# A change to a kernel

A Trainium2 kernel in Tile for eight cores. Each change is traced through the code before it is run; then its result is given, and at the end why.

## The inputs

From the reference program:

~~~python
kernel_name = 'mk_recurrent_d1_jaxref_r4_e9a0b2'
~~~

The reference program's inputs, by name, type and shape, before any split over the cores:

~~~text
L0_attn_x: bfloat16 [4, 1024, 256]
L0_attn_W_in: bfloat16 [8, 1024, 256]
L0_attn_conv_w: bfloat16 [8, 512, 4]
L0_attn_conv_b: bfloat16 [8, 512]
L0_attn_W_x: bfloat16 [8, 48, 512]
L0_attn_W_dt: bfloat16 [8, 512, 16]
L0_attn_b_dt: bfloat16 [8, 512]
L0_attn_A_log: bfloat16 [8, 512, 16]
L0_attn_D_par: bfloat16 [8, 512]
L0_attn_W_out: bfloat16 [8, 256, 512]
L0_ffn_Wr: bfloat16 [256, 8]
L0_ffn_W1: bfloat16 [8, 256, 1024]
L0_ffn_b1: bfloat16 [8, 1024]
L0_ffn_W2: bfloat16 [8, 1024, 256]
L0_ffn_b2: bfloat16 [8, 256]
~~~

## The kernel

This version passes the check below.

~~~python
from collections import deque
from contextlib import ExitStack
from concourse import mybir, bass
from concourse.libnrt import get_dma_mask_from_physical, logical_to_physical_core_id, PhysicalAddress
from concourse.masks import make_identity
BF = mybir.dt.bfloat16
F = mybir.dt.float32
ACT = mybir.ActivationFunctionType
OP = mybir.AluOpType
POOL = mybir.EngineType.Pool
DEPTH, T, TC, NCH = 8, 1024, 512, 2
NS = 16
FMAX = 3.4028234663852886e38
LIM = 1048576.0
XLIM = 1e24
MANUAL = {mybir.EngineType.Activation, mybir.EngineType.PE, mybir.EngineType.DVE}
def input_shard_spec():
    row = ("core_a", "core_b")
    return {
        "L0_attn_x": (row, None, None),
        "L0_attn_conv_w": (None, "hbm", None),
        "L0_attn_conv_b": (None, "hbm"),
        "L0_attn_W_dt": (None, "hbm", None),
        "L0_attn_b_dt": (None, "hbm"),
        "L0_attn_A_log": (None, "hbm", None),
        "L0_attn_D_par": (None, "hbm"),
    }
def kernel(tc, ins, outs):
    nc = tc.nc
    V, S, G, PE, SY = nc.vector, nc.scalar, nc.gpsimd, nc.tensor, nc.sync
    I = {k[3:]: v for k, v in ins.items()}
    I = {k.replace("attn_", "").replace("ffn_", ""): v for k, v in I.items()}
    out = outs[0]
    hs = SY.partition_id() % 2
    hv = V.partition_id() % 2
    with ExitStack() as st:
        cst = st.enter_context(tc.sbuf_pool(name="cst", bufs=1))
        dram = st.enter_context(tc.tile_pool(name="dr", bufs=1, space=bass.MemoryType.DRAM))
        ps = st.enter_context(tc.psum_pool(name="ps", bufs=3))
        psb = st.enter_context(tc.psum_pool(name="psb", bufs=3))
        psy = st.enter_context(tc.psum_pool(name="psy", bufs=1))
        def cl_tile(shape, dt, name):
            return ps.tile(shape, dt, name=name, tag="cl")
        idb = cst.tile([128, 128], BF, name="idb")
        make_identity(nc, idb[:])
        idf = cst.tile([128, 128], F, name="idf")
        make_identity(nc, idf[:])
        onec = cst.tile([128, 1], BF, name="onec")
        V.memset(onec[:], 1.0)
        ones = cst.tile([1, 128], BF, name="ones")
        V.memset(ones[:], 1.0)
        pown = cst.tile([1, NCH, TC], F, name="pown")
        ppar = cst.tile([1, NCH, TC], F, name="ppar")
        x32 = cst.tile([128, 2, T], F, name="x32")
        xb = cst.tile([128, 2, 3 + T], BF, name="xb")
        xto = cst.tile([128, 4, 256], BF, name="xto")
        gate = cst.tile([128, 4, 256], BF, name="gate")
        acc = cst.tile([128, 4, 256], F, name="acc")
        xob = cst.tile([128, 2, 4, 128], BF, name="xob")
        oh = cst.tile([128, 4, 8], F, name="oh")
        b1c = cst.tile([128, 8, 8], F, name="b1c")
        ur = cst.tile([128, NCH, 2, TC], BF, name="ur")
        yr = cst.tile([128, NCH, 2, TC], BF, name="yr")
        dB_d = [dram.tile([128 * 8193], BF, name=f"dB_d{i}") for i in range(2)]
        C_d = [dram.tile([16, TC], BF, name=f"C_d{i}") for i in range(2)]
        every = cst.tile([128, 8, 512], BF, name="every")
        every0 = dram.tile([8, 128, 512], BF, name="every0")
        def full(d, r):
            return d[0:128 * r].rearrange("(k r) -> k r", r=r)
        def diag(d, r):
            return d[:].rearrange("(k r) -> k r", r=r + 1)[:, 0:r].rearrange("k (n m) -> k n m", m=128)[:, :, 0]
        rt = st.enter_context(tc.sbuf_pool(name="rt", bufs=1))
        wt = st.enter_context(tc.sbuf_pool(name="wt", bufs=2))
        w1p = st.enter_context(tc.sbuf_pool(name="w1p", bufs=1))
        wt3 = st.enter_context(tc.sbuf_pool(name="wt3", bufs=3))
        cc = st.enter_context(tc.collective(replica_groups=[list(range(8))], shared_outs=[ur[:], yr[:], every[:], every0[:], ppar[:]], sems=8))
        def exchange(dst, src, sem):
            for arm in tc.SwitchCoreId([POOL], n=128):
                pd = logical_to_physical_core_id(arm.logical ^ 1, 0, trn_type="TRN2")
                mask = get_dma_mask_from_physical(arm.pa.phys, pd)
                pa = PhysicalAddress.from_phys(pd)
                cc.remote_dma(dst, src, remote_sem=sem, pid=pa.pnc, routing_id=pa.rid, dma_engine_mask=mask)
            cc.wait_inc(sem, bin(mask).count("1"), acquire=[dst])
        def prep_load(l):
            wi = w1p.tile([128, 4, 256], BF, name="wi")
            for j in range(2):
                SY.dma_start(wi[:, j, :], I["W_in"][l, bass.ds(hs * 256 + j * 128, 128), :])
                SY.dma_start(wi[:, 2 + j, :], I["W_in"][l, bass.ds(hs * 256 + 512 + j * 128, 128), :])
            cw = w1p.tile([128, 2, 4], BF, name="cw")
            SY.dma_start(cw[:], I["conv_w"][l].rearrange("(b p) r -> p b r", p=128))
            al = w1p.tile([128, 2, 16], BF, name="al")
            SY.dma_start(al[:], I["A_log"][l].rearrange("(b p) r -> p b r", p=128))
            vec = w1p.tile([128, 3, 2], BF, name="vec")
            for j, nm in enumerate(("conv_b", "b_dt", "D_par")):
                SY.dma_start(vec[:, j, :], I[nm][l].rearrange("(b p) -> p b", p=128))
            wd = w1p.tile([128, 2, 16], BF, name="wd")
            SY.dma_start(wd[:], I["W_dt"][l].rearrange("(b p) r -> p b r", p=128))
            wo = w1p.tile([128, 2, 2, 256], BF, name="wo")
            wx = w1p.tile([48, 2, 256], BF, name="wx")
            for s in range(2):
                off = hs * 256 if s == 0 else hs * (-256) + 256
                SY.dma_start(wx[:, s, :], I["W_x"][l, :, bass.ds(off, 256)])
                for db in range(2):
                    SY.dma_start(wo[:, db, s, :], I["W_out"][l, db * 128:(db + 1) * 128, bass.ds(off, 256)])
            return wi, cw, al, vec, wd, wo, wx
        def prep(l, W, loads):
            wi, cw, al, vec, wd, wo, wx = loads
            bias = wt.tile([128, 2, 2], F, name="bias")
            G.tensor_copy(bias[:], vec[:, 0:2, :])
            W["bias"] = bias
            dcw = w1p.tile([128, 8, 128], BF, name="dcw")
            for b in range(2):
                G.tensor_tensor(dcw[:, 4 * b:4 * b + 4], idb[:].unsqueeze(1).to_broadcast([128, 4, 128]), cw[:, b, :].unsqueeze(2).to_broadcast([128, 4, 128]), OP.mult)
            A = wt.tile([128, 2, NS], F, name="A")
            S.activation(A[:], al[:], ACT.Exp)
            G.tensor_scalar(A[:], A[:], -1.0, None, OP.mult)
            W["A"] = A
            dD = wt3.tile([128, 2, 128], BF, name="dD")
            G.tensor_tensor(dD[:], idb[:].unsqueeze(1).to_broadcast([128, 2, 128]), vec[:, 2, :].unsqueeze(2).to_broadcast([128, 2, 128]), OP.mult)
            W["dD"] = dD
            yield 1
            wxt = wt.tile([128, 4, 49], BF, name="wxt")
            V.memset(wxt[:, :, 48:49], 1.0)
            p = cl_tile([128, 4, 48], BF, "p_wx")
            for q in range(4):
                PE.transpose(p[:, q, :], wx[:, q // 2, (q % 2) * 128:(q % 2 + 1) * 128], idb[0:48, 0:48])
            S.activation(wxt[:, :, 0:48], p[:], ACT.Copy)
            W["wxt"] = wxt
            yield 1
            wdt = wt.tile([16, 2, 128], BF, name="wdt")
            p = cl_tile([16, 2, 128], BF, "p_wd")
            for cb in range(2):
                PE.transpose(p[:, cb, :], wd[:, cb, :], idb[:])
            S.activation(wdt[:], p[:], ACT.Copy)
            W["wdt"] = wdt
            yield 1
            wz = wt.tile([128, 2, 2, 128], BF, name="wz")
            p = cl_tile([128, 2, 2, 128], BF, "p_wz")
            for db in range(2):
                for cb in range(2):
                    PE.transpose(p[:, db, cb, :], wi[:, 2 + cb, db * 128:(db + 1) * 128], idb[:])
            S.activation(wz[:], p[:], ACT.Copy)
            W["wz"] = wz
            yield 1
            wk = wt.tile([128, 2, 2, 4, 128], BF, name="wk")
            for db in range(2):
                for cb in range(2):
                    p = cl_tile([128, 4, 128], F, "p_wk")
                    for k in range(4):
                        PE.matmul(p[:, k, :], wi[:, cb, db * 128:(db + 1) * 128], dcw[:, cb * 4 + k, :], start=True, stop=True)
                    S.activation(wk[:, db, cb], p[:], ACT.Copy)
                    yield 1
            W["wk"] = wk
            wot = wt3.tile([128, 4, 2, 128], BF, name="wot")
            p = cl_tile([128, 4, 2, 128], BF, "p_wo")
            for q in range(4):
                for db in range(2):
                    PE.transpose(p[:, q, db, :], wo[:, db, q // 2, (q % 2) * 128:(q % 2 + 1) * 128], idb[:])
                if q == 1:
                    yield 1
            S.activation(wot[:], p[:], ACT.Copy)
            W["wot"] = wot
            yield 1
        def router():
            xo32 = rt.tile([128, 2, 4, 128], F, name="xo32")
            for db in range(2):
                V.tensor_copy(xo32[:, db].rearrange("p (c b) k -> p c b k", b=2), x32[:, db, :].rearrange("p (c h k b) -> p c h b k", h=2, k=128, b=2)[:, :, bass.ds(hv, 1), :, :].squeeze(2))
            G.tensor_copy(xob[:], xo32[:])
            wr32 = rt.tile([128, 2, 8], F, name="wr32")
            V.tensor_copy(wr32[:], wr[:])
            pl = cl_tile([128, 4, 8], F, "pl")
            for c in range(4):
                for db in range(2):
                    PE.matmul(pl[:, c, :], xo32[:, db, c, :], wr32[:, db, :], start=(db == 0), stop=(db == 1))
            lg = rt.tile([128, 4, 8], F, name="lg")
            V.tensor_copy(lg[:], pl[:])
            mx = rt.tile([128, 4], F, name="mx")
            V.reduce_max(mx[:], lg[:], axis=mybir.AxisListType.X)
            mxb = mx[:].unsqueeze(2).to_broadcast([128, 4, 8])
            yield 1
            sh = rt.tile([128, 4, 8], F, name="sh")
            V.tensor_tensor(sh[:], lg[:], mxb, OP.subtract)
            S.activation(sh[:], sh[:], ACT.Exp)
            sm = rt.tile([128, 4], F, name="sm")
            V.reduce_sum(sm[:], sh[:], axis=mybir.AxisListType.X)
            pm = rt.tile([128, 4], F, name="pm")
            V.reciprocal(pm[:], sm[:])
            rank = rt.tile([128, 4, 8], F, name="rank")
            for e in range(8):
                V.memset(rank[:, :, e], float(8 - e))
            V.tensor_tensor(oh[:], lg[:], mxb, OP.is_ge)
            V.tensor_tensor(oh[:], oh[:], rank[:], OP.mult)
            V.reduce_max(mx[:], oh[:], axis=mybir.AxisListType.X)
            V.tensor_tensor(oh[:], oh[:], mxb, OP.is_equal)
            V.tensor_tensor(oh[:], oh[:], pm[:].unsqueeze(2).to_broadcast([128, 4, 8]), OP.mult)
            yield 1
            pb = cl_tile([128, 8, 8], BF, "pb")
            for fb in range(8):
                PE.transpose(pb[:, fb, :], b1r[:, fb * 128:(fb + 1) * 128], idb[0:8, 0:8])
            V.tensor_copy(b1c[:], pb[:])
            yield 1
        with ExitStack() as s1:
            p1 = s1.enter_context(tc.sbuf_pool(name="p1", bufs=1))
            xt = p1.tile([128, 8, 256], BF, name="xt")
            for q in range(2):
                SY.dma_start(xt[:, 4 * q:4 * q + 4, :], I["x"][0].rearrange("(t p) d -> p t d", p=128)[:, 4 * q:4 * q + 4, :])
            loads0 = prep_load(0)
            for c in range(NCH):
                SY.dma_start(xto[:, 2 * c:2 * c + 2, :], I["x"][0, bass.ds(hs * 256 + c * TC, 256), :].rearrange("(p b) d -> p b d", b=2))
            wr = rt.tile([128, 2, 8], BF, name="wr")
            SY.dma_start(wr[:], I["Wr"][:, :].rearrange("(b p) e -> p b e", p=128))
            b1r = rt.tile([8, 1024], BF, name="b1r")
            SY.dma_start(b1r[:], I["b1"][:, :])
            z = p1.tile([128, 4096], BF, name="zeros")
            G.memset(z[:], 0.0)
            for d in dB_d:
                for hh in range(2):
                    SY.dma_start(full(d, 8192)[:, hh * 4096:(hh + 1) * 4096], z[:])
            st6 = p1.tile([128, 8, 6], F, name="st6")
            mv = p1.tile([128, 8, 2], F, name="mv")
            for t in range(8):
                V.bn_stats(st6[:, t, :], xt[:, t, :])
                V.bn_aggr(mv[:, t, :], st6[:, t, :])
            rstd = p1.tile([128, 8], F, name="rstd")
            V.tensor_scalar(rstd[:], mv[:, :, 1], 1e-5, None, OP.add)
            S.activation(rstd[:], rstd[:], ACT.Ln)
            S.activation(rstd[:], rstd[:], ACT.Exp, scale=-0.5)
            xn = p1.tile([128, 8, 256], F, name="xn")
            for t in range(8):
                V.tensor_scalar(xn[:, t, :], xt[:, t, :], mv[:, t, 0:1], rstd[:, t:t + 1], OP.subtract, OP.mult)
            V.memset(xb[:, :, 0:3], 0.0)
            for q in range(2):
                for db in range(2):
                    pt = cl_tile([128, 512], F, "pt")
                    for j in range(4):
                        PE.transpose(pt[:, j * 128:(j + 1) * 128], xn[:, 4 * q + j, db * 128:(db + 1) * 128], idf[:])
                    S.activation(xb[:, db, 3 + q * 512:3 + (q + 1) * 512], pt[:], ACT.Copy)
                    V.tensor_copy(x32[:, db, q * 512:(q + 1) * 512], pt[:])
            Ws = {0: {}}
            for _ in prep(0, Ws[0], loads0):
                pass
        apool = st.enter_context(tc.sbuf_pool(name="apool", bufs=7))
        hpool = st.enter_context(tc.sbuf_pool(name="hpool", bufs=7))
        ctp = st.enter_context(tc.sbuf_pool(name="ctp", bufs=5))
        qp = st.enter_context(tc.sbuf_pool(name="qp", bufs=3))
        cl = st.enter_context(tc.sbuf_pool(name="cl", bufs=2))
        c1 = st.enter_context(tc.sbuf_pool(name="c1", bufs=1))
        def pre(l, c, W, R):
            i = l * NCH + c
            t0 = c * TC
            R["W"] = W
            u = cl.tile([128, 2, TC], BF, name="u")
            px = [cl_tile([128, TC], F, f"px{cb}") for cb in range(2)]
            for db in range(2):
                for cb in range(2):
                    for k in range(4):
                        PE.matmul(px[cb][:], W["wk"][:, db, cb, k, :], xb[:, db, t0 + k:t0 + k + TC], start=(k == 0 and db == 0), stop=(k == 3 and db == 1))
                    if db == 0 or cb == 0:
                        yield 1
            zs = cl.tile([128, 2, TC], BF, name="zs")
            pz = [cl_tile([128, TC], F, f"pz{cb}") for cb in range(2)]
            for cb in range(2):
                S.activation(u[:, cb], px[cb][:], ACT.Silu, bias=W["bias"][:, 0, cb:cb + 1])
            hold[0] = 1
            for cb in range(2):
                for db in range(2):
                    PE.matmul(pz[cb][:], W["wz"][:, db, cb, :], xb[:, db, 3 + t0:3 + t0 + TC], start=(db == 0), stop=(db == 1))
                if cb == 0:
                    yield 3
            for cb in range(2):
                S.activation(zs[:, cb], pz[cb][:], ACT.Silu)
            hold[0] = 0
            yield 2
            V.tensor_scalar(u[:], u[:], LIM, None, OP.min)
            exchange(ur[:, c], u[:], cc.sems[c])
            R["u"], R["zs"] = u, zs
            yield 6
            us = [u[:, 0, :], u[:, 1, :], ur[:, c, 0, :], ur[:, c, 1, :]]
            pd = cl_tile([49, TC], F, "pd")
            for q in range(4):
                PE.matmul(pd[:], W["wxt"][:, q, :], us[q], start=(q == 0), stop=(q == 3))
            xd = cl.tile([49, TC], BF, name="xd")
            R["xd"] = xd
            pbt = cl_tile([128, 4, NS], F, "pbt")
            for kb in range(4):
                for q in range(4):
                    PE.matmul(pbt[:, kb, :], us[q][:, kb * 128:(kb + 1) * 128], W["wxt"][:, q, 16:32], start=(q == 0), stop=(q == 3))
                if kb == 1:
                    yield 1
            V.tensor_scalar(xd[:], pd[:], LIM, -LIM, OP.min, OP.max)
            cd, dd = C_d[i % 2], dB_d[i % 2]
            SY.dma_start(cd[:], xd[32:48, :])
            yield 1
            bt = c1.tile([128, 4, NS], BF, name="bt")
            V.tensor_scalar(bt[:], pbt[:], LIM, -LIM, OP.min, OP.max)
            SY.dma_start(diag(dd, 8192), bt[:].rearrange("p b n -> p (b n)"))
            dl = cl.tile([128, 2, TC], BF, name="dl")
            pdt = [cl_tile([128, TC], F, f"pdt{cb}") for cb in range(2)]
            for cb in range(2):
                PE.matmul(pdt[cb][:], W["wdt"][:, cb, :], xd[0:16, :], start=True, stop=True)
            for cb in range(2):
                S.activation(dl[:, cb], pdt[cb][:], ACT.Softplus, bias=W["bias"][:, 1, cb:cb + 1])
            yield 1
            R["dB"] = []
            R["cb"] = []
            for q in range(4):
                dB = qp.tile([128, 4, 4, 128], BF, name="dB")
                if i == 0 and q == 0:
                    V.tensor_tensor(dB[:], idb[:].unsqueeze(1).unsqueeze(1).to_broadcast([128, 4, 4, 128]), bt[:, :, 0:4].unsqueeze(3).to_broadcast([128, 4, 4, 128]), OP.mult)
                else:
                    SY.dma_start(dB[:], full(dd, 8192).rearrange("p (b n m) -> p b n m", n=16, m=128)[:, :, 4 * q:4 * q + 4, :])
                R["dB"].append(dB)
                ct = qp.tile([128, 4, TC], BF, name="cbt")
                SY.dma_start(ct[:], cd[4 * q:4 * q + 4, :].unsqueeze(0).to_broadcast([128, 4, TC]))
                R["cb"].append(ct)
            yield 6
            du = c1.tile([128, 2, TC], BF, name="du")
            V.tensor_tensor(du[:], dl[:], u[:], OP.mult)
            R["dl"] = dl
            yield 1
            pT = cl_tile([128, 2, 4, 128], BF, "pT")
            for cb in range(2):
                for kb in range(4):
                    PE.transpose(pT[:, cb, kb, :], du[:, cb, kb * 128:(kb + 1) * 128], idb[:])
            duT = cl.tile([128, 2, 4, 128], BF, name="duT")
            S.activation(duT[:], pT[:], ACT.Copy)
            R["duT"] = duT
            yield 1
        def mass(l, c, R):
            xa = c1.tile([49, TC], BF, name="xa")
            S.activation(xa[:], R["xd"][:], ACT.Abs)
            yield 1
            pm_ = cl_tile([1, TC], F, "pmass")
            for cb in range(2):
                PE.matmul(pm_[:], onec[:], R["zs"][:, cb, :], start=(cb == 0), stop=False)
            PE.matmul(pm_[:], onec[0:49], xa[:], start=False, stop=True)
            yield 2
            if l == 0:
                S.activation(pown[:, c, :], pm_[:], ACT.Copy)
            else:
                ms = c1.tile([1, TC], F, name="ms")
                S.activation(ms[:], pm_[:], ACT.Copy)
                G.tensor_tensor(pown[:, c, :], pown[:, c, :], ms[:], OP.add)
            if l == DEPTH - 1:
                exchange(ppar[:, c], pown[:, c], cc.sems[6 + c])
            yield 1
        def post(l, c, R):
            W, py = R["W"], R["py"]
            xf = c1.tile([128, 2, 2, 128], F, name="xf")
            t0 = c * TC
            yg = c1.tile([128, 2, TC], BF, name="yg")
            for cb in range(2):
                V.scalar_tensor_tensor(yg[:, cb], R["zs"][:, cb], LIM, py[:, cb], OP.min, OP.mult)
            exchange(yr[:, c], yg[:], cc.sems[2 + c])
            yield 7
            ys = [yg[:, 0, :], yg[:, 1, :], yr[:, c, 0, :], yr[:, c, 1, :]]
            po = [cl_tile([128, TC], F, f"po{db}") for db in range(2)]
            for db in range(3):
                if db < 2:
                    for q in range(4):
                        PE.matmul(po[db][:], W["wot"][:, q, db, :], ys[q], start=(q == 0), stop=(q == 3))
                if db > 0 and l == DEPTH - 1:
                    own = "p (h k b) -> p h b k"
                    V.tensor_tensor(xf[:, db - 1].unsqueeze(1), po[db - 1][:].rearrange(own, h=2, b=2)[:, bass.ds(hv, 1)], x32[:, db - 1, t0:t0 + TC].rearrange(own, h=2, b=2)[:, bass.ds(hv, 1)], OP.add)
                elif db > 0:
                    V.tensor_tensor(x32[:, db - 1, t0:t0 + TC], po[db - 1][:], x32[:, db - 1, t0:t0 + TC], OP.add)
                    V.tensor_scalar(xb[:, db - 1, 3 + t0:3 + t0 + TC], x32[:, db - 1, t0:t0 + TC], XLIM, -XLIM, OP.min, OP.max)
                yield 1
            if l == DEPTH - 1:
                yield from final(c, xf)
        def moe_load(e):
            w1 = c1.tile([128, 2, 1024], BF, name="w1")
            w2 = c1.tile([128, 8, 256], BF, name="w2")
            b2 = c1.tile([1, 256], BF, name="b2")
            SY.dma_start(w1[:], I["W1"][e].rearrange("(b p) f -> p b f", p=128))
            SY.dma_start(w2[:], I["W2"][e].rearrange("(b p) f -> p b f", p=128))
            SY.dma_start(b2[:], I["b2"][e:e + 1, :])
            return w1, w2, b2
        def moe(e, loads):
            w1, w2, b2 = loads
            h = c1.tile([128, 8, 512], BF, name="h")
            for fb in range(8):
                ph = cl_tile([128, 512], F, "ph")
                for db in range(2):
                    PE.matmul(ph[:], w1[:, db, fb * 128:(fb + 1) * 128], xob[:, db].rearrange("p c k -> p (c k)"), start=(db == 0), stop=(db == 1))
                S.activation(h[:, fb, :], ph[:], ACT.Gelu, bias=b1c[:, fb, e:e + 1])
                hold[0] = 1 if fb < 7 else 0
                yield 1
            for c in range(4):
                po = cl_tile([128, 256], F, "po")
                for fb in range(8):
                    PE.matmul(po[:], h[:, fb, c * 128:(c + 1) * 128], w2[:, fb, :], start=(fb == 0), stop=False)
                    if fb == 3:
                        yield 1
                PE.matmul(po[:], ones[:], b2[:], start=False, stop=True)
                yield 1
                if e == 0:
                    V.tensor_scalar(acc[:, c, :], po[:], oh[:, c, e:e + 1], None, OP.mult)
                else:
                    V.scalar_tensor_tensor(acc[:, c, :], po[:], oh[:, c, e:e + 1], acc[:, c, :], OP.mult, OP.add)
                yield 1
            if e == 7:
                S.activation(gate[:], acc[:], ACT.Silu)
        def keep(c):
            init = 0.0 if c == 0 else pown[:, c - 1, TC - 1:TC]
            V.tensor_tensor_scan(pown[:, c, :], pown[:, c, :], ppar[:, c, :], init, OP.max, OP.max)
            ok = c1.tile([1, 2, 128], BF, name="ok")
            V.tensor_scalar(ok[:].unsqueeze(1), pown[:, c, :].rearrange("p (h k b) -> p h b k", h=2, b=2)[:, bass.ds(hv, 1), :, :], 0.99 * LIM, None, OP.is_lt)
            yield 1
            pk = cl_tile([128, 2], F, "pk")
            for b in range(2):
                PE.matmul(pk[:, b:b + 1], ok[:, b, :], onec[0:1], start=True, stop=True)
            yield 2
            kp = c1.tile([128, 2], F, name="kp")
            V.tensor_copy(kp[:], pk[:])
            for b in range(2):
                V.tensor_scalar(gate[:, 2 * c + b, :], gate[:, 2 * c + b, :], kp[:, b:b + 1], None, OP.mult)
            yield 1
        def final(c, xf):
            t0 = c * TC
            pf = cl_tile([128, 2, 256], F, "pf")
            for b in range(2):
                for db in range(2):
                    PE.transpose(pf[:, b, db * 128:(db + 1) * 128], xf[:, db, b, :], idf[:])
            yield 2
            s = c1.tile([128, 2, 256], F, name="sfin")
            o = c1.tile([128, 2, 256], BF, name="o")
            for b in range(2):
                V.scalar_tensor_tensor(s[:, b], pf[:, b], FMAX, gate[:, 2 * c + b, :], OP.min, OP.mult)
                V.scalar_tensor_tensor(o[:, b], s[:, b], -FMAX, xto[:, 2 * c + b, :], OP.max, OP.add)
            ev = every[:] if c else every0[:].rearrange("r p f -> p r f")
            inc = cc.remote_dma_broadcast_einops(ev, o[:].rearrange("p b d -> p (b d)"), remote_sem=cc.sems[4 + c], repeat="R p f -> S p R f")
            cc.wait_inc(cc.sems[4 + c], inc, acquire=[ev])
            for b in range(4):
                (SY if b % 2 == 0 else S).dma_start(out[b, t0:t0 + TC, :].rearrange("(r p b) d -> p r (b d)", r=2, b=2), ev[:, 2 * b:2 * b + 2])
            yield 1
        hold = [0]
        class Side:
            def __init__(self, *gens):
                self.q, self.wait = deque(gens), 0
            def step(self):
                if self.wait > 0:
                    self.wait -= 1
                    return False
                while self.q:
                    d = next(self.q[0], None)
                    if d is None:
                        self.q.popleft()
                        continue
                    self.wait = d - 1
                    return True
                return False
            def drain(self):
                while self.q:
                    self.wait = 0
                    self.step()
        n = DEPTH * NCH
        LA, LAG, LB, NSTEP = 12, 6, 1, 32
        Rs = {0: {}}
        order = [(q, cb, j) for q in range(4) for cb in range(2) for j in range(4)]
        def emit_exp(i, s):
            R = Rs[i]
            q, cb, j = order[s]
            if j % 2 == 0:
                R.setdefault("a", {})[s // 2] = apool.tile([128, 2, TC], F, name="a")
            S.activation(R["a"][s // 2][:, j % 2, :], R["dl"][:, cb, :], ACT.Exp, scale=R["W"]["A"][:, cb, 4 * q + j:4 * q + j + 1])
        def emit_b(i, s):
            R = Rs[i]
            q, cb, j = order[s]
            bp = psb.tile([128, TC], F, name="bp")
            for kb in range(4):
                PE.matmul(bp[:, kb * 128:(kb + 1) * 128], R["duT"][:, cb, kb, :], R["dB"][q][:, kb, j, :], start=True, stop=True)
            R.setdefault("bs", {})[s] = bp
        def emit_y(i, s):
            R = Rs[i]
            q, cb, j = order[s]
            if s == 0:
                R["py"] = psy.tile([128, 2, TC], F, name="py")
            py = R["py"]
            if q == 0 and j == 0:
                PE.matmul(py[:, cb, :], R["W"]["dD"][:, cb, :], R["u"][:, cb, :], start=True, stop=False)
            PE.matmul(py[:, cb, :], idb[:], R["ct"].pop(s), start=False, stop=(q == 3 and j == 3))
        with tc.manual_schedule(engines=MANUAL):
            Side(pre(0, 0, Ws[0], Rs[0])).drain()
            exp_at, y_q = [0, 0], deque()
            hc = ml = None
            ploads = prep_load(1)
            b_at = [0, 0]
            moe_at = {2 * e + 1: e for e in range(7)} | {14: 7}
            def advance_exp(i, s, most):
                while most > 0:
                    ei, es = exp_at
                    if ei >= n or ei * NSTEP + es > i * NSTEP + s + LA or ei not in Rs or "dl" not in Rs[ei]:
                        return
                    emit_exp(ei, es)
                    es += 1
                    exp_at[:] = [ei, es] if es < NSTEP else [ei + 1, 0]
                    most -= 1
            def advance_b(i, s):
                while b_at[0] * NSTEP + b_at[1] <= i * NSTEP + s + LB:
                    bi, bs = b_at
                    if bi >= n or bi not in Rs or "duT" not in Rs[bi]:
                        return
                    emit_b(bi, bs)
                    bs += 1
                    b_at[:] = [bi, bs] if bs < NSTEP else [bi + 1, 0]
            for i in range(n):
                l, c = divmod(i, NCH)
                chain, fill = [], []
                fill.append(mass(l, c, Rs[i]))
                if i > 0:
                    def late(i=i):
                        yield 2 * LAG
                        while any(a == i - 1 for a, _ in y_q):
                            yield 1
                        yield from post(*divmod(i - 1, NCH), Rs[i - 1])
                    chain.append(late())
                if i == 0:
                    fill.append(router())
                if c == 0 and l + 1 < DEPTH:
                    Ws[l + 1] = {}
                    fill.insert(0, prep(l + 1, Ws[l + 1], ploads))
                elif c == 1 and l + 2 < DEPTH:
                    ploads = prep_load(l + 2)
                if i + 1 in moe_at:
                    ml = moe_load(moe_at[i + 1])
                if i in moe_at:
                    fill.insert(0, moe(moe_at[i], mloads))
                mloads = ml
                if i + 1 < n:
                    ln, cn = divmod(i + 1, NCH)
                    Rs[i + 1] = {}
                    chain.append(pre(ln, cn, Ws[ln], Rs[i + 1]))
                if i == n - 1:
                    fill += [keep(0), keep(1)]
                chain, fill = Side(*chain), Side(*fill)
                if i == 0:
                    chain.wait = fill.wait = 12
                    advance_exp(0, 0, LA)
                new = cl.tile([128, 2, NS], F, name="hc")
                for s in range(NSTEP):
                    q, cb, j = order[s]
                    if not hold[0]:
                        advance_exp(i, s, 3 if s == 0 and i == 0 else 2)
                    while exp_at[0] < i or exp_at[0] == i and exp_at[1] <= s:
                        advance_exp(i, s, 1)
                    if s == NSTEP - 1:
                        chain.drain()
                        fill.drain()
                    R = Rs[i]
                    advance_b(i, s)
                    busy = s < NSTEP - 1 and chain.step()
                    if j % 2 == 0:
                        H = hpool.tile([128, 2, TC], BF, name="H")
                    init = 0.0 if c == 0 else hc[:, cb, 4 * q + j:4 * q + j + 1]
                    V.tensor_tensor_scan(H[:, j % 2, :], R["a"][s // 2][:, j % 2, :], R["bs"].pop(s)[:], init, OP.mult, OP.add)
                    if j % 2 == 1:
                        R["a"].pop(s // 2)
                        if c < NCH - 1:
                            G.tensor_copy(new[:, cb, 4 * q + j - 1:4 * q + j + 1], H[:, :, TC - 1])
                        ct = ctp.tile([128, 2, TC], BF, name="ct")
                        (V if i == n - 1 and s >= NSTEP - 3 else G).tensor_tensor(ct[:], H[:], R["cb"][q][:, j - 1:j + 1, :], OP.mult)
                        R.setdefault("ct", {})
                        for k in range(2):
                            R["ct"][s - 1 + k] = ct[:, k, :]
                            y_q.append((i, s - 1 + k))
                    most = 2
                    while y_q and most > 0:
                        yi, ys_ = y_q[0]
                        if i * NSTEP + s - (yi * NSTEP + ys_) < LAG or (ys_ < 4 and yi == i and s < LAG + 3):
                            break
                        y_q.popleft()
                        emit_y(yi, ys_)
                        most -= 1
                    if s < NSTEP - 1:
                        busy = chain.step() or busy
                        if not busy or s % 3 == 0:
                            fill.step()
                hc = new
            while y_q:
                emit_y(*y_q.popleft())
            Side(post(DEPTH - 1, 1, Rs[n - 1])).drain()
~~~

## The check

Each version is built for the chip and then run in the instruction-level simulator with its race detector on. The run must end, and the outputs must be finite and agree with the reference within bounds. A version can fail by a data race, a semaphore race, a deadlock, NaN or inf, wrong values, a read of memory that it has not written, or a refusal by the build. The simulator fills memory that was never written with NaN and refuses most reads of bytes that still belong to an earlier tile. Tile gives a tile its slot at its first write; tiles of one tag take their slots in the order in which the code first writes them, while other ready work may be reordered; a deadlock over slots is found when the kernel is built. The race detector takes semaphore waits and drains, with what follows from them, as order. Queue order serves between TensorE's matmuls and transposes, except in the row-tile case below; on another engine it does not order a compute instruction's write after an earlier compute instruction's read, whatever the distance. It also counts as data races, when nothing orders them, two engines on one PSUM bank and 32-partition quadrant, reads included; two matmuls from different row tiles of one tiling mode into one bank and quadrant; and two Pool instructions in which different Q7 cores both read or both write the same 16 partitions, the cores being counted from each operand's start partition. A wait on an engine's compute instruction covers its earlier compute instructions. Most reads of SBUF or PSUM bytes last written under another tensor's name are refused, padding included.

## Change 1, to the kernel above

~~~diff
--- before.py
+++ after.py
@@ -13,6 +13,7 @@
 FMAX = 3.4028234663852886e38
 LIM = 1048576.0
 XLIM = 1e24
+BIG, ALOG = 1e20, 41.0
 MANUAL = {mybir.EngineType.Activation, mybir.EngineType.PE, mybir.EngineType.DVE}
 def input_shard_spec():
     row = ("core_a", "core_b")
@@ -37,7 +38,7 @@
         cst = st.enter_context(tc.sbuf_pool(name="cst", bufs=1))
         dram = st.enter_context(tc.tile_pool(name="dr", bufs=1, space=bass.MemoryType.DRAM))
         ps = st.enter_context(tc.psum_pool(name="ps", bufs=3))
-        psb = st.enter_context(tc.psum_pool(name="psb", bufs=3))
+        psb = st.enter_context(tc.psum_pool(name="psb", bufs=2))
         psy = st.enter_context(tc.psum_pool(name="psy", bufs=1))
         def cl_tile(shape, dt, name):
             return ps.tile(shape, dt, name=name, tag="cl")
@@ -54,8 +55,8 @@
         x32 = cst.tile([128, 2, T], F, name="x32")
         xb = cst.tile([128, 2, 3 + T], BF, name="xb")
         xto = cst.tile([128, 4, 256], BF, name="xto")
-        gate = cst.tile([128, 4, 256], BF, name="gate")
-        acc = cst.tile([128, 4, 256], F, name="acc")
+        acc = cst.tile([128, 4, 256], BF, name="acc")
+        gate = acc
         xob = cst.tile([128, 2, 4, 128], BF, name="xob")
         oh = cst.tile([128, 4, 8], F, name="oh")
         b1c = cst.tile([128, 8, 8], F, name="b1c")
@@ -112,7 +113,8 @@
             for b in range(2):
                 G.tensor_tensor(dcw[:, 4 * b:4 * b + 4], idb[:].unsqueeze(1).to_broadcast([128, 4, 128]), cw[:, b, :].unsqueeze(2).to_broadcast([128, 4, 128]), OP.mult)
             A = wt.tile([128, 2, NS], F, name="A")
-            S.activation(A[:], al[:], ACT.Exp)
+            G.tensor_scalar(A[:], al[:], ALOG, -ALOG, OP.min, OP.max)
+            S.activation(A[:], A[:], ACT.Exp)
             G.tensor_scalar(A[:], A[:], -1.0, None, OP.mult)
             W["A"] = A
             dD = wt3.tile([128, 2, 128], BF, name="dD")
@@ -240,9 +242,9 @@
             for _ in prep(0, Ws[0], loads0):
                 pass
         apool = st.enter_context(tc.sbuf_pool(name="apool", bufs=7))
-        hpool = st.enter_context(tc.sbuf_pool(name="hpool", bufs=7))
-        ctp = st.enter_context(tc.sbuf_pool(name="ctp", bufs=5))
-        qp = st.enter_context(tc.sbuf_pool(name="qp", bufs=3))
+        hpool = st.enter_context(tc.sbuf_pool(name="hpool", bufs=4))
+        ctp = st.enter_context(tc.sbuf_pool(name="ctp", bufs=6))
+        qp = st.enter_context(tc.sbuf_pool(name="qp", bufs=4))
         cl = st.enter_context(tc.sbuf_pool(name="cl", bufs=2))
         c1 = st.enter_context(tc.sbuf_pool(name="c1", bufs=1))
         def pre(l, c, W, R):
@@ -305,8 +307,8 @@
             R["cb"] = []
             for q in range(4):
                 dB = qp.tile([128, 4, 4, 128], BF, name="dB")
-                if i == 0 and q == 0:
-                    V.tensor_tensor(dB[:], idb[:].unsqueeze(1).unsqueeze(1).to_broadcast([128, 4, 4, 128]), bt[:, :, 0:4].unsqueeze(3).to_broadcast([128, 4, 4, 128]), OP.mult)
+                if i == 0 and q < 2:
+                    (V if q == 0 else G).tensor_tensor(dB[:], idb[:].unsqueeze(1).unsqueeze(1).to_broadcast([128, 4, 4, 128]), bt[:, :, 4 * q:4 * q + 4].unsqueeze(3).to_broadcast([128, 4, 4, 128]), OP.mult)
                 else:
                     SY.dma_start(dB[:], full(dd, 8192).rearrange("p (b n m) -> p b n m", n=16, m=128)[:, :, 4 * q:4 * q + 4, :])
                 R["dB"].append(dB)
@@ -316,6 +318,13 @@
             yield 6
             du = c1.tile([128, 2, TC], BF, name="du")
             V.tensor_tensor(du[:], dl[:], u[:], OP.mult)
+            if c > 0:
+                a0 = cl.tile([128, 2, NS], F, name="a0")
+                V.tensor_tensor(a0[:], W["A"][:], dl[:, :, 0:1].to_broadcast([128, 2, NS]), OP.mult)
+                S.activation(a0[:], a0[:], ACT.Exp)
+                R["a0"] = a0
+                R["inj"] = cl.tile([128, 2, NS], BF, name="inj")
+            V.memset(dl[:, :, 0:1], BIG)
             R["dl"] = dl
             yield 1
             pT = cl_tile([128, 2, 4, 128], BF, "pT")
@@ -345,12 +354,11 @@
                 exchange(ppar[:, c], pown[:, c], cc.sems[6 + c])
             yield 1
         def post(l, c, R):
-            W, py = R["W"], R["py"]
+            W = R["W"]
             xf = c1.tile([128, 2, 2, 128], F, name="xf")
             t0 = c * TC
-            yg = c1.tile([128, 2, TC], BF, name="yg")
-            for cb in range(2):
-                V.scalar_tensor_tensor(yg[:, cb], R["zs"][:, cb], LIM, py[:, cb], OP.min, OP.mult)
+            emit_yg(l * NCH + c, 1)
+            yg = R["yg"]
             exchange(yr[:, c], yg[:], cc.sems[2 + c])
             yield 7
             ys = [yg[:, 0, :], yg[:, 1, :], yr[:, c, 0, :], yr[:, c, 1, :]]
@@ -455,34 +463,45 @@
                     self.wait = 0
                     self.step()
         n = DEPTH * NCH
-        LA, LAG, LB, NSTEP = 12, 6, 1, 32
+        LA, LAG, LB, NSTEP, NPAIR = 12, 6, 1, 32, 16
         Rs = {0: {}}
-        order = [(q, cb, j) for q in range(4) for cb in range(2) for j in range(4)]
+        order = [(q, cb, j) for cb in range(2) for q in range(4) for j in range(4)]
         def emit_exp(i, s):
             R = Rs[i]
             q, cb, j = order[s]
             if j % 2 == 0:
                 R.setdefault("a", {})[s // 2] = apool.tile([128, 2, TC], F, name="a")
             S.activation(R["a"][s // 2][:, j % 2, :], R["dl"][:, cb, :], ACT.Exp, scale=R["W"]["A"][:, cb, 4 * q + j:4 * q + j + 1])
-        def emit_b(i, s):
+        def emit_b(i, p):
             R = Rs[i]
-            q, cb, j = order[s]
-            bp = psb.tile([128, TC], F, name="bp")
-            for kb in range(4):
-                PE.matmul(bp[:, kb * 128:(kb + 1) * 128], R["duT"][:, cb, kb, :], R["dB"][q][:, kb, j, :], start=True, stop=True)
-            R.setdefault("bs", {})[s] = bp
+            bp = psb.tile([128, 2, TC], F, name="bp")
+            for k in range(2):
+                q, cb, j = order[2 * p + k]
+                for kb in range(4):
+                    carry = kb == 0 and i % NCH > 0
+                    PE.matmul(bp[:, k, kb * 128:(kb + 1) * 128], R["duT"][:, cb, kb, :], R["dB"][q][:, kb, j, :], start=True, stop=not carry)
+                    if carry:
+                        PE.matmul(bp[:, k, 0:1], idb[:], R["inj"][:, cb, 4 * q + j:4 * q + j + 1], start=False, stop=True)
+            R.setdefault("bs", {})[p] = bp
+        def emit_inj(i, cb, hc):
+            R = Rs[i]
+            V.tensor_tensor(R["inj"][:, cb], R["a0"][:, cb], hc[:, cb], OP.mult)
         def emit_y(i, s):
             R = Rs[i]
             q, cb, j = order[s]
-            if s == 0:
-                R["py"] = psy.tile([128, 2, TC], F, name="py")
-            py = R["py"]
             if q == 0 and j == 0:
-                PE.matmul(py[:, cb, :], R["W"]["dD"][:, cb, :], R["u"][:, cb, :], start=True, stop=False)
-            PE.matmul(py[:, cb, :], idb[:], R["ct"].pop(s), start=False, stop=(q == 3 and j == 3))
+                R["py"] = psy.tile([128, TC], F, name="py")
+                PE.matmul(R["py"][:], R["W"]["dD"][:, cb, :], R["u"][:, cb, :], start=True, stop=False)
+            PE.matmul(R["py"][:], idb[:], R["ct"].pop(s), start=False, stop=(q == 3 and j == 3))
+        def emit_yg(i, cb):
+            R = Rs[i]
+            if cb == 0:
+                R["yg"] = cl.tile([128, 2, TC], BF, name="yg")
+            V.scalar_tensor_tensor(R["yg"][:, cb], R["zs"][:, cb], LIM, R["py"][:], OP.min, OP.mult)
+            gated.add((i, cb))
         with tc.manual_schedule(engines=MANUAL):
             Side(pre(0, 0, Ws[0], Rs[0])).drain()
-            exp_at, y_q = [0, 0], deque()
+            exp_at, y_q, gated, late_yg = [0, 0], deque(), set(), []
             hc = ml = None
             ploads = prep_load(1)
             b_at = [0, 0]
@@ -496,14 +515,14 @@
                     es += 1
                     exp_at[:] = [ei, es] if es < NSTEP else [ei + 1, 0]
                     most -= 1
-            def advance_b(i, s):
-                while b_at[0] * NSTEP + b_at[1] <= i * NSTEP + s + LB:
+            def advance_b(i, p):
+                while b_at[0] * NPAIR + b_at[1] <= i * NPAIR + p + LB:
                     bi, bs = b_at
                     if bi >= n or bi not in Rs or "duT" not in Rs[bi]:
                         return
                     emit_b(bi, bs)
                     bs += 1
-                    b_at[:] = [bi, bs] if bs < NSTEP else [bi + 1, 0]
+                    b_at[:] = [bi, bs] if bs < NPAIR else [bi + 1, 0]
             for i in range(n):
                 l, c = divmod(i, NCH)
                 chain, fill = [], []
@@ -542,37 +561,46 @@
                     q, cb, j = order[s]
                     if not hold[0]:
                         advance_exp(i, s, 3 if s == 0 and i == 0 else 2)
-                    while exp_at[0] < i or exp_at[0] == i and exp_at[1] <= s:
-                        advance_exp(i, s, 1)
-                    if s == NSTEP - 1:
-                        chain.drain()
-                        fill.drain()
                     R = Rs[i]
-                    advance_b(i, s)
-                    busy = s < NSTEP - 1 and chain.step()
-                    if j % 2 == 0:
+                    p = s // 2
+                    if s % 2 == 0:
+                        while exp_at[0] < i or exp_at[0] == i and exp_at[1] <= s + 1:
+                            advance_exp(i, s, 1)
+                        if s == 2 and c > 0:
+                            emit_inj(i, 1, hc)
+                        if s == NSTEP - 2:
+                            chain.drain()
+                            fill.drain()
+                            if c + 1 < NCH:
+                                emit_inj(i + 1, 0, new)
+                        advance_b(i, p)
+                        busy = s < NSTEP - 2 and chain.step()
                         H = hpool.tile([128, 2, TC], BF, name="H")
-                    init = 0.0 if c == 0 else hc[:, cb, 4 * q + j:4 * q + j + 1]
-                    V.tensor_tensor_scan(H[:, j % 2, :], R["a"][s // 2][:, j % 2, :], R["bs"].pop(s)[:], init, OP.mult, OP.add)
-                    if j % 2 == 1:
-                        R["a"].pop(s // 2)
+                        flat = "p k t -> p (k t)"
+                        V.tensor_tensor_scan(H[:].rearrange(flat), R["a"].pop(p)[:].rearrange(flat), R["bs"].pop(p)[:].rearrange(flat), 0.0, OP.mult, OP.add)
                         if c < NCH - 1:
-                            G.tensor_copy(new[:, cb, 4 * q + j - 1:4 * q + j + 1], H[:, :, TC - 1])
+                            G.tensor_copy(new[:, cb, 4 * q + j:4 * q + j + 2], H[:, :, TC - 1])
                         ct = ctp.tile([128, 2, TC], BF, name="ct")
-                        (V if i == n - 1 and s >= NSTEP - 3 else G).tensor_tensor(ct[:], H[:], R["cb"][q][:, j - 1:j + 1, :], OP.mult)
-                        R.setdefault("ct", {})
+                        (V if i == n - 1 and s >= NSTEP - 4 else G).tensor_tensor(ct[:], H[:], R["cb"][q][:, j:j + 2, :], OP.mult)
                         for k in range(2):
-                            R["ct"][s - 1 + k] = ct[:, k, :]
-                            y_q.append((i, s - 1 + k))
-                    most = 2
-                    while y_q and most > 0:
-                        yi, ys_ = y_q[0]
-                        if i * NSTEP + s - (yi * NSTEP + ys_) < LAG or (ys_ < 4 and yi == i and s < LAG + 3):
-                            break
-                        y_q.popleft()
-                        emit_y(yi, ys_)
-                        most -= 1
-                    if s < NSTEP - 1:
+                            R.setdefault("ct", {})[s + k] = ct[:, k, :]
+                            y_q.append((i, s + k))
+                        while late_yg:
+                            emit_yg(*late_yg.pop())
+                        most = 4
+                        while y_q and most > 0:
+                            yi, ys_ = y_q[0]
+                            before = (yi, 0) if ys_ == 16 else (yi - 1, 1)
+                            if i * NSTEP + s - (yi * NSTEP + ys_) < LAG - 1 or ys_ % 16 == 0 and before[0] >= 0 and before not in gated:
+                                break
+                            y_q.popleft()
+                            emit_y(yi, ys_)
+                            if ys_ == 15:
+                                late_yg.append((yi, 0))
+                            most -= 1
+                    else:
+                        busy = s < NSTEP - 2 and chain.step()
+                    if s < NSTEP - 2:
                         busy = chain.step() or busy
                         if not busy or s % 3 == 0:
                             fill.step()
~~~

### Trace

1. The diff, hunk by hunk.
 - `BIG, ALOG` added.
 - `psb` goes from 3 to 2 buffers.
 - `acc` becomes BF and `gate` is the same tile.
 - `A` is clamped by G before the Exp.
 - `hpool` 7 to 4, `ctp` 5 to 6, `qp` 3 to 4.
 - At i = 0, `dB` for q = 1 is built by G.
 - `pre` gains `a0`, `inj` and `V.memset(dl[:, :, 0:1], BIG)`.
 - `post` takes `yg` from `emit_yg`; `yg` moves from `c1` to `cl`.
 - `order` puts cb outermost; `bp` holds two steps; a carry matmul is added; `py` shrinks to [128, TC] per cb.
 - The loop works per pair with one flat scan; the drain moves to s = 30; the y loop gains `gated` and `late_yg`.

2. PSUM banks. `ps` has 3 of 2 KiB, `psb` 2 tiles of [128, 2, 512] F at 4 KiB = 4 banks, `psy` 1 bank. The sum is 8 of 8.

3. SBUF, bytes per partition, padded to 32.
 - `cst`: 256+512+32+256+4096+4096+8192+4128+2048+2048+2048+128+256+4096+4096+8192 = 44480.
 - `rt` 6720; `wt` 2×6208 = 12416; `w1p` 7360; `wt3` 7680. Running total 78656.
 - `apool` 28672, `hpool` 8192, `ctp` 12288, `qp` 4×8192 = 32768. Running total 160576.
 - `cl`: u, zs, dl, duT, yg at 2048 each, xd 1024, hc 128, a0 128, inj 64 = 11584, twice 23168. Running total 183744.
 - `c1`: 128+2048+1024+2048+2048+4096+4096+512+8192+512+32+2048+1024 = 27808. Total 211552.
 The Trainium skill page on SBUF gives about 208 KiB usable, so about 1,200 bytes remain. `p1` closes before `apool` opens. It fits, tightly.

4. The reset by `BIG`. Does exp give zero at t = 0? The clamp gives |A| between exp(-41) = 1.6e-18 and exp(41) = 6.4e17. Times 1e20 that is 156 to 6.4e37: below the fp32 maximum, and exp(-156) is below the smallest fp32. So a = 0 at column 0 of each half, and in the flat 1024-column scan column 512 gives 0·state + b. The state is finite, so no 0·inf appears.

5. Who else needs the true `dl` column 0? `du` reads it before the memset, and `a0` too. `R["dl"]` is set after the memset, and `advance_exp` asks for `"dl"`, so every Exp reads the altered column. The memset is a V write after V reads of `dl`. Tile records WAR dependencies and supplies the waits; no critical section encloses these lines.

6. The carry. For c = 1 the first column must be exp(A·dl0)·h + b. `emit_b` writes columns 0:128 with start=True, then `bp[:, k, 0:1]` with `idb` and `inj` with start=False. The Trainium skill page on PSUM says a matmul without first_mm adds where the bit is set; the preceding matmul set it. kb = 1..3 with start=True clear the bank's bits but not data, after column 0 is complete. k = 1 lies in its own bank. All of these are on PE, full rows, in order. The matmul over columns 0:128 has stop=False and the add into `bp[:, k, 0:1]` has stop=True; the same page says last_mm has no observable effect on hardware.

7. Is `inj` written before each read? cb = 0: `emit_inj(i + 1, 0, new)` at s = 30 comes after `chain.drain()`, which ran `pre(i+1)` and so set `a0`, and before `advance_b(i, 15)`, which with LB = 1 emits b(i+1, 0). `new[:, 0]` was filled by pairs 0..7. cb = 1: at s = 2 of the next i, with `hc = new`; the first cb = 1 pair is p = 8, emitted at p = 7. `new[:, 1]` got its last pair at s = 30 of the previous i. Both halves are covered, and c = 0 needs none.

8. `apool`. At s = 2p the Exp reaches step 2p + 12, pair p + 6. Seven slots hold p..p+6, so pair p + 6 takes the slot of p - 1, whose scan has been emitted. The `while` with `<= s + 1` puts both halves before the scan.

9. The single `py` bank. At s = 20, step 15 has distance 5 = LAG - 1, so it is emitted and `late_yg` gets (i, 0). At s = 22 `emit_yg(i, 0)` runs before the y loop, which then emits 16 and 17. Step 31 goes at s = 4 of the next i. `late` yields 12 and two chain steps run per s, so it resumes at step 13, the first at s = 6; no entry of i - 1 is left and `post` calls `emit_yg(i-1, 1)`. That gates y(i, 0), emitted later at s = 6. `R["py"]` is replaced only after its gate. At the end the trailing loop emits the rest, then `post` gates (15, 1).

10. Can slots of `ctp`, `hpool` and `psb` form a cycle? y of pair p is emitted at iteration p + 3, so four ct tiles are outstanding and six exist. ct(p) takes the slot of ct(p-6), whose y lies at p - 3. H(p) needs G done with H(p-4). b(p+1) needs scan p - 1, emitted before. Each wait looks backward in emission order.

11. `qp` with four slots. dB(i+1, q) takes the slot of dB(i, q). b(i, 15) is emitted at p = 14, before b(i+1, 0). The cbt load for q = 3 waits for the G product of pair 15 of i, emitted later, but that load is on SY, outside `MANUAL`, and its first reader is G at pair 6 of i + 1. No manual instruction ahead of pair 15 needs it.

12. `dB` at i = 0, q = 1: G, SBUF operands from partition 0, slice `4 * q:4 * q + 4` matching the DMA's layout. Every core stays in its own 16 partitions.

13. `acc` in BF. `oh` has one nonzero expert per token, so the other seven terms add zero and only one rounding occurs; Silu runs in place at i = 14, `keep` at i = 15. Accuracy is barely touched. `inj` in BF rounds a state that already came from the BF `H`.

14. `yg` in `cl`: tile i takes the slot of i - 2, whose `post` ended in iteration i - 1. The exchange semaphores and their order are unchanged. `ps` still sees at most two chain tiles and one fill tile held over a yield.

15. Weighing. No fault is established. The riskiest new access is the one-column add into `bp[:, k, 0:1]`, which comes right after the start=True matmul over columns 0:128; the narrow points are the spare bytes (about 1,200) and the half-stopped group. The forecast is a pass.

Verdict before the run: it passes the check (chance of passing: 75 in 100).

### Result

The version passed the check.

## Why change 1 passed

A near version produced NaN or inf:

~~~text
concourse.bass_interp.WorkerFailure: Worker process crashed during simulation: 1 (exit code 1), 2 (exit code 1), 3 (exit code 1), 4 (exit code 1), 7 (exit code 1), 8 (exit code 1)
Worker 1 raised bass_rust.NonfiniteError: dt.bfloat16@dl_535_set:[[1024, 128], [1, 512]]_scaled_and_biased has 128 nonfinite elements, 0.1953125%
(The other workers' errors are in this exception's `raised`, and on stderr.)
~~~

From that version to this one:

~~~diff
--- before.py
+++ after.py
@@ -14,5 +14,5 @@
 LIM = 1048576.0
 XLIM = 1e24
-BIG, AMIN = 1e30, 1e-27
+BIG, ALOG = 1e20, 41.0
 MANUAL = {mybir.EngineType.Activation, mybir.EngineType.PE, mybir.EngineType.DVE}
 def input_shard_spec():
@@ -114,6 +114,7 @@
                 G.tensor_tensor(dcw[:, 4 * b:4 * b + 4], idb[:].unsqueeze(1).to_broadcast([128, 4, 128]), cw[:, b, :].unsqueeze(2).to_broadcast([128, 4, 128]), OP.mult)
             A = wt.tile([128, 2, NS], F, name="A")
-            S.activation(A[:], al[:], ACT.Exp)
-            G.tensor_scalar(A[:], A[:], -1.0, -AMIN, OP.mult, OP.min)
+            G.tensor_scalar(A[:], al[:], ALOG, -ALOG, OP.min, OP.max)
+            S.activation(A[:], A[:], ACT.Exp)
+            G.tensor_scalar(A[:], A[:], -1.0, None, OP.mult)
             W["A"] = A
             dD = wt3.tile([128, 2, 128], BF, name="dD")
~~~

The place most easily broken is column 0 of `dl`, set by `V.memset(dl[:, :, 0:1], BIG)`. The flat scan crosses from one step to the next there. The Exp must give exactly 0, while `scale * in` must stay finite.

The near version had `BIG` = 1e30 and bounded `A` on the small side alone (`-AMIN`). 1e30·|A| passes the fp32 maximum, 3.4e38, once |A| exceeds 3.4e8, that is, `A_log` above about 19.6. The message names a scaled-and-biased `dl` tile with 128 nonfinite elements, 0.1953125% of 128 × 512: as many as there are partitions. That fits column 0 in a step whose `A` was that large on every partition, the count that this column alone would give.

Here `G.tensor_scalar(A[:], al[:], ALOG, -ALOG, OP.min, OP.max)` runs before the Exp, so |A| lies between 1.6e-18 and 6.4e17. Times 1e20 this gives 156 to 6.4e37: finite above, and exp(-156) is 0 in fp32 below.

The deciding rule is the finite check on the activation's affine result, which comes from the message. The Trainium skill's ScalarE page says Exp of −Inf gives 0, so on the chip the near version may have been harmless there; not run.

The trace in hindsight. The forecast was right. Step 4 decided it: it multiplied both ends of the clamp by `BIG` and found 156 and 6.4e37; the near version lacked the upper bound. Recounted: 211552 bytes of SBUF with about 1,200 spare, 8 PSUM banks, `late` resuming at the 13th chain step at s = 6, step 31 emitted at s = 4.

Step 15 ranked the one-column add in `bp` as riskiest; the near run shows that the product in step 4 was the narrower place. The pass settles, for the build and simulator, the tight space, the single `py` bank and the half-stopped group. Step 11 rests in part on how Tile places SY loads outside `MANUAL`.

To carry over. When a large sentinel in an activation's input forces Exp to zero, multiply it by both ends of the scale's range: the product must stay within fp32 at the top and still underflow the Exp at the bottom. A floor on the scale settles the bottom alone.
